# A change to a kernel

A Trainium2 kernel in raw Bass. Each change is traced through the code before it is run; then its result is given, and at the end why.

## The inputs

The reference program's inputs, by name, type and shape:

~~~text
x: float32 [4096, 128]
adj: float32 [4096, 4096]
L0_gnn_context: float32 [4096, 256]
L0_gnn_W_common: float32 [128, 256]
L0_gnn_w_left: float32 [128]
L0_gnn_b_left: float32 []
L0_gnn_w_right: float32 [128]
L0_gnn_b_right: float32 []
L0_ffn_Wr: float32 [128, 8]
L0_ffn_br: float32 [8]
L0_ffn_ln_g: float32 [8, 128]
L0_ffn_ln_b: float32 [8, 128]
L0_ffn_W1: float32 [8, 128, 512]
L0_ffn_b1: float32 [8, 512]
L0_ffn_W2: float32 [8, 512, 128]
L0_ffn_b2: float32 [8, 128]
~~~

## The kernel

This version passes the check below. Parts that the changes do not touch are left out, as marked.

~~~python
import concourse.bass as bass
from concourse import mybir
from contextlib import ExitStack
FP32 = mybir.dt.float32
FP32R = mybir.dt.float32r
U32 = mybir.dt.uint32
ALU = mybir.AluOpType
BF16 = mybir.dt.bfloat16
I32 = mybir.dt.int32
ACT = mybir.ActivationFunctionType
AX_X = mybir.AxisListType.X
P = 128
N = 4096
D = 128
T = N // P
KC = 256 // P
IT = 4
G = T // IT
GI = IT * P
JC = 512
C = N // JC
JB = JC // P
RING = 4
NB = N // P
E = 8
H = 512
HB = H // P
DA = D + 1
SLOPE = 0.2
EPS = 1e-5
DEEP = 4
POST_T, POST_TWIN, POST_EXP = 11, 14, 18
POST_OWN = 49
PW = D + 2
TR = 2 * P
REGION = N + TR
NT = 40
PADS = E * REGION
SPARE = NT - 2 * N // TR
class Count:
    def __init__(self, engine, sem):
        self.engine, self.sem, self.base, self.n = engine, sem, 0, 0
    def __call__(self, instruction):
        instruction.then_inc(self.sem, 1)
        self.n += 1
        self.wait()
    def mark(self, instruction):
        instruction.then_inc(self.sem, 1)
        self.n += 1
    def wait(self):
        self.engine.wait_ge(self.sem, self.base + self.n)
    def enter(self, i, per_step):
        self.outside, self.per_step = self.base + self.n, per_step
        self.base, self.n = self.outside + i * per_step, 0
    def leave(self, steps):
        assert self.n == self.per_step, (self.n, self.per_step)
        self.base, self.n = self.outside + steps * self.per_step, 0
def build(nc, x, adj, context, W_common, w_left, b_left, w_right, b_right,
          Wr, br, ln_g, ln_b, W1, b1, W2, b2, out):
    ctx = ExitStack()
    with ctx:
        def sb(name, shape, dt=FP32):
            return ctx.enter_context(nc.sbuf_tensor(name, shape, dt))
        def sem(name):
            return ctx.enter_context(nc.semaphore(name))
        routed_rows = nc.dram_tensor("routed_rows", (PADS + SPARE * TR, PW), FP32, kind="Internal").ap()
        results = nc.dram_tensor("results", (2 * N + (E + SPARE) * TR, D), FP32, kind="Internal").ap()
        ring = sb("adj_ring", [P, RING, IT, JC])
        mring = sb("mask_ring", [P, RING, IT, JC], BF16)
        xt = sb("x_rows", [P, T, D])
        xh = sb("x_norm_aug", [P, T, DA])
        beta_row = sb("beta_row", [P, GI])
        wide = sb("wide", [P, 2 * E * H])
        ctx_sb = wide[:, :].rearrange("p (t k) -> p t k", t=T)
        w1 = wide[:, 0:E * H]
        w2 = wide[:, E * H:2 * E * H]
        b1c = sb("b1_columns", [P, E * HB])
# ... lines 78 to 81 left out
        ident = sb("ident", [P, P])
        identb = sb("ident_bf16", [P, P], BF16)
        ones = sb("ones", [P, P])
        onesb = sb("ones_bf16", [P, P], BF16)
        before = sb("before", [P, P], BF16)
        diag = sb("diag", [P, IT, P])
        wc_sb = sb("w_common", [P, KC * P])
        wlr = sb("w_left_right", [P, 2])
        wck = sb("w_folded", [P, KC, 2])
        blr = sb("b_left_right", [P, 2])
        ctxT = sb("context_T", [P, 2, IT * P])
        lr = sb("left_right", [P, 2, T])
        rmax = sb("r_max", [P, 4])
        uv = sb("u_v_minus_u", [P, 3, T])
        lR = sb("left_plus_R", [P, T])
        beta = sb("beta", [P, T])
        stats = sb("stats", [P, T, 6])
        ms = sb("mean_scratch", [P, 6, T])
        half = sb("minus_half", [P, T])
# ... lines 101 to 119 left out
        hold = sb("hold", [P, 1])
        dest = sb("dest", [P, T, 2])
        pay = sb("payload", [P, IT, 2, PW])
        padt = sb("padding", [P, 2 * E, PW])
# ... lines 124 to 141 left out
        flat = ring[:].rearrange("p a b c -> p (a b c)")
        w1_hi = flat[:, 0:E * H]
        res = flat.rearrange("p (k t d) -> p k t d", k=2, t=T)
        ps = ctx.enter_context(nc.psum_tensor("psum", [P, 8, 512], FP32))
        SUMS, TURN, Y_T, SMALL = 0, 2, 6, 7
        psH, psX, psY = 0, 4, 6
        ld_small, ld_x, ld_w = sem("ld_small"), [sem("ld_x0"), sem("ld_x1")], sem("ld_w")
        ld_ctx = [sem(f"ld_ctx{k}") for k in range(4)]
        ld_bias = sem("ld_bias")
        adj_ld = [sem(f"adj_loaded{k}") for k in range(RING)]
        consts = sem("consts_ready")
        dve_own, act_own, pool_own, pool_held = sem("dve_own"), sem("act_own"), sem("pool_own"), sem("pool_held")
        folded, folded_sb = sem("folded"), sem("folded_sb")
        ctxT_ps, ctxT_sb, ctxT_used = sem("ctxT_ps"), sem("ctxT_sb"), sem("ctxT_used")
        rowmax, allmax, u_ready, beta_in, beta_ok = (sem(n) for n in ("rowmax", "allmax", "u_ready", "beta_in", "beta_ok"))
        diag_ready, brow_ps = sem("diag_ready"), sem("brow_ps")
        var_ready, rstd_ready = sem("var_ready"), sem("rstd_ready")
# ... lines 159 to 167 left out
        h_ps, h_gelu, spares_set, spares_out = sem("h_ps"), sem("h_gelu"), sem("spares_set"), sem("spares_out")
# ... lines 169 to 173 left out
        context_v = context.rearrange("(t p) k -> p t k", p=P)
        x_v = x.rearrange("(t p) d -> p t d", p=P)
        def steps(engine, body, own=None, per_step=0):
            for q in range(4):
                body(0, q)
# ... lines 179 to 187 left out
        def exists(h, q):
            return not (isinstance(h, int) and not 0 <= 4 * h + q < NT)
        block = ctx.enter_context(nc.Block())
        @block.sync
        def _(sp):
            def load(g, c):
                sp.dma_start(ring[:, c % RING], adj_v[g, c]).then_inc(adj_ld[c % RING], 16)
            sp.dma_start(wlr[:, 0:1], w_left.rearrange("(h o) -> h o", o=1)).then_inc(ld_small, 16)
            sp.dma_start(wlr[:, 1:2], w_right.rearrange("(h o) -> h o", o=1)).then_inc(ld_small, 16)
            sp.dma_start(wc_sb[:], W_common).then_inc(ld_small, 16)
            for col, b in ((0, b_left), (1, b_right)):
                sp.dma_start(blr[:, col:col + 1], b.rearrange("(a o) -> a o", a=1).broadcast_to([P, 1])).then_inc(ld_small, 16)
            for k in range(4):
                sp.dma_start(ctx_sb[:, 8 * k:8 * k + 8], context_v[:, 8 * k:8 * k + 8]).then_inc(ld_ctx[k], 16)
            for k in range(2):
                sp.dma_start(xt[:, 16 * k:16 * k + 16], x_v[:, 16 * k:16 * k + 16]).then_inc(ld_x[k], 16)
            for c in range(RING):
                load(0, c)
            sp.wait_ge(spares_set, 1)
            sp.dma_start(routed_rows[PADS:PADS + SPARE * TR].rearrange("(j p) w -> p j w", p=P), padt[:]).then_inc(spares_out, 16)
            def loads(g, last):
                for c in range(C - RING if last else C):
                    sp.wait_ge(tested, g * C + (c + 1))
                    load(g + (1 if c >= C - RING else 0), (c + RING) % C)
            loads(0, False)
            sp.wait_ge(ctxT_ps, T // 2)
            sp.dma_start(w1.rearrange("p (e h) -> p e h", e=E), W1.rearrange("e d h -> d e h")).then_inc(ld_w, 16)
            sp.dma_start(w2.rearrange("p (e k d) -> p e k d", e=E, k=HB), W2.rearrange("e (k p) d -> p e k d", p=P)).then_inc(ld_w, 16)
            with sp.Fori(1, G - 1) as g:
                loads(g, False)
            loads(G - 1, True)
            sp.wait_ge(table_ok, 1)
            for e in range(E):
                at = sp.value_load(pad_at[0:1, e:e + 1], min_val=e * REGION, max_val=e * REGION + N)
                sp.dma_start(routed_rows[bass.ds(at, TR)].rearrange("(a p) w -> p a w", p=P), padt[:, 2 * e:2 * e + 2]).then_inc(pads_out, 16)
            sp.wait_ge(pads_out, 16 * E)
            sp.wait_ge(scattered, 16 * 2 * T)
            def rows_in(h, q):
                if not (isinstance(h, int) and h == 0):
                    sp.wait_ge(row_info, 4 * h + (q - 3))
                at = sp.value_load(table[0:1, 1, bass.ds(4 * h + q, 1)], min_val=0, max_val=PADS + (SPARE - 1) * TR)
                sp.dma_start(xs[:, q], routed_rows[bass.ds(at, TR)].rearrange("(a p) w -> p a w", p=P)).then_inc(xs_ld[q], 16)
            steps(sp, rows_in)
            for q in range(4):
                sp.wait_ge(sent[q], 32 * (NT // 4))
            for k in range(4):
                for o in range(2):
                    sp.dma_start(res[:, o, 8 * k:8 * k + 8],
                                 results[o * N + k * 8 * P:o * N + (k + 1) * 8 * P].rearrange("(t p) d -> p t d", p=P)).then_inc(res_ld[k], 16)
            for k in range(4):
                sp.wait_ge(summed, k + 1)
                sp.dma_start(out_v[:, 8 * k:8 * k + 8], res[:, 0, 8 * k:8 * k + 8]).then_inc(stored, 16)
            sp.wait_ge(stored, 16 * 4)
        @block.gpsimd
        def _(pool):
            own = Count(pool, pool_own)
            for c, (s, n) in enumerate(((masked, DEEP), (p_free, DEEP), (turned, DEEP * JB), (sums_free, 1))):
                nc.gpsimd.memset(held[:, c + 1:c + 2], 0.0).then_inc(s, n)
            nc.gpsimd.memset(ones[:], 1.0).then_inc(pool_own, 1)
            own.n += 1
            own.mark(nc.gpsimd.memset(onesb[:], 1.0))
            own(nc.gpsimd.memset(padt[:], 0.0))
            for dst, src, op in ((ident, ones, ALU.is_equal), (identb, onesb, ALU.is_equal)):
                nc.gpsimd.affine_select(out=dst[:], in_=src[:], compare_op=op, fill=0.0, base=0,
                                        pattern=[[-1, P]], channel_multiplier=1).then_inc(consts, 1)
            nc.gpsimd.memset(half[:], -0.5).then_inc(consts, 1)
            nc.gpsimd.affine_select(out=before[:], in_=onesb[:], compare_op=ALU.is_gt, fill=0.0, base=0,
                                    pattern=[[1, P]], channel_multiplier=-1).then_inc(consts, 1)
            nc.gpsimd.memset(xh[:, :, D:DA], 1.0).then_inc(consts, 1)
            for t, pattern, base, mult in ((iota8[:], [[1, E]], 0, 0), (region0[:], [[REGION, E]], 0, 0), (carry[:], [[REGION, E]], 0, 0),
                                           (kk[:], [[1, NT]], 0, 0)):
                nc.gpsimd.iota(t, pattern=pattern, base=base, channel_multiplier=mult,
                               allow_small_or_imprecise_dtypes=True).then_inc(consts, 1)
            nc.gpsimd.iota(dest[:], pattern=[[P, T], [N, 2]], base=0, channel_multiplier=1,
                           allow_small_or_imprecise_dtypes=True).then_inc(consts, 1)
            pool.dma_start(wr_sb[:], Wr).then_inc(ld_bias, 16)
            with nc.allow_non_contiguous_dma(reason="1024 elements each"):
                pool.dma_start(gcol[:], ln_g.rearrange("e d -> d e")).then_inc(ld_bias, 16)
                pool.dma_start(bcol[:], ln_b.rearrange("e d -> d e")).then_inc(ld_bias, 16)
            pool.dma_start(br_row[:], br.rearrange("(a e) -> a e", a=1).broadcast_to([P, E])).then_inc(ld_bias, 16)
            pool.dma_start(b2_row[:], b2.rearrange("(a e) d -> a (e d)", a=1).broadcast_to([P, E * D])).then_inc(ld_bias, 16)
            with nc.allow_non_contiguous_dma(reason="4096 elements"):
                pool.dma_start(b1c[:].rearrange("p (e j) -> p e j", e=E), b1.rearrange("e (j p) -> p e j", p=P)).then_inc(ld_bias, 16)
            nc.gpsimd.iota(padt[:, :, D], pattern=[[P, 2 * E]], base=2 * N + TR * E, channel_multiplier=1,
                           allow_small_or_imprecise_dtypes=True).then_inc(spares_set, 1)
            pool.wait_ge(rowmax, 1)
            nc.gpsimd.partition_all_reduce(rmax[:, 1:2], rmax[:, 0:1], P, bass.bass_isa.ReduceOp.max).then_inc(allmax, 1)
            pool.wait_ge(consts, 3)
            def diagonal(g):
                nc.gpsimd.tensor_tensor(diag[:], ident[:].unsqueeze(1).broadcast_to([P, IT, P]),
                                        beta[:, bass.ds(IT * g, IT)].unsqueeze(2).broadcast_to([P, IT, P]), ALU.mult).then_inc(diag_ready, 1)
            pool.wait_ge(var_ready, 1)
            nc.gpsimd.tensor_tensor(ms[:, 5, 0:16], ms[:, 4, 0:16], half[:, 0:16], ALU.pow).then_inc(rstd_ready, 1)
            pool.wait_ge(beta_ok, 1)
            diagonal(0)
            pool.wait_ge(var_ready, 2)
            nc.gpsimd.tensor_tensor(ms[:, 5, 16:32], ms[:, 4, 16:32], half[:, 0:16], ALU.pow).then_inc(rstd_ready, 1)
            def carry_wait(done):
                pool.wait_ge(pool_held, done + 1)
                nc.gpsimd.tensor_tensor(held[:, 0:1], held[:, 0:1], held[:, 0:1], ALU.mult).then_inc(pool_held, 1)
            nc.gpsimd.memset(held[:, 0:1], 0.0).then_inc(pool_held, 1)
            def next_diagonal(g):
                pool.wait_ge(brow_ps, g + 1)
                diagonal(g + 1)
            def post(g):
                for k in range(2):
                    pool.wait_ge(var_ready, 2 * g + (k + 3))
                    nc.gpsimd.tensor_tensor(ms[:, 5, 0:IT], ms[:, 4, 0:IT], half[:, 0:IT], ALU.pow).then_inc(rstd_ready, 1)
                pool.wait_ge(xn_ready, g + 1)
                nc.gpsimd.tensor_copy(pay[:, :, :, D], dest[:, bass.ds(IT * g, IT)]).then_inc(pay_ready, 1)
                pool.wait_ge(pay_ready, 2 * g + 2)
                pool.wait_ge(slot_ok, g + 1)
                carry_wait(g)
                for i in range(IT):
                    for k in range(2):
                        pool.indirect_dma_start(out=routed_rows, out_offset=bass.IndirectOffsetOnAxis(ap=slot[:, i, k:k + 1], axis=0),
                                                in_=pay[:, i, k], in_offset=None).then_inc(scattered, 16)
                pool.wait_ge(scattered, 16 * 2 * IT * (g + 1))
            next_diagonal(0)
            pool.wait_ge(spares_out, 16)
            nc.gpsimd.iota(padt[:, :, D], pattern=[[P, 2 * E]], base=2 * N, channel_multiplier=1,
                           allow_small_or_imprecise_dtypes=True).then_inc(consts, 1)
            with pool.Fori(1, G - 1) as g:
                next_diagonal(g)
# ... lines 312 to 314 left out
            def send(h, q):
                pool.wait_ge(y_gated, 4 * h + (q + 1))
                carry_wait(4 * h + (q + G))
                for a in range(2):
                    pool.indirect_dma_start(out=results, out_offset=bass.IndirectOffsetOnAxis(ap=dq[:, q, a:a + 1], axis=0),
                                            in_=yo[:, q, a], in_offset=None).then_inc(sent[q], 16)
            steps(pool, send)
        @block.scalar
        def _(act):
            own = Count(act, act_own)
            for n in range(T // 2):
                act.wait_ge(ctxT_ps, n + 1)
                if n >= 2:
                    act.wait_ge(ctxT_used, n - 1)
                nc.scalar.activation(ctxT[:, n % 2], ps[:, 5 + n % 2], ACT.Copy).then_inc(ctxT_sb, 1)
            act.wait_ge(allmax, 2)
            nc.scalar.activation(uv[:, 0], lr[:, 1], ACT.Exp, bias=rmax[:, 2:3]).then_inc(u_ready, 1)
            nc.scalar.activation(uv[:, 1], lr[:, 1], ACT.Exp, bias=rmax[:, 3:4], scale=SLOPE).then_inc(u_ready, 1)
            act.wait_ge(beta_in, 1)
            nc.scalar.activation(beta[:], lR[:], ACT.Exp, scale=SLOPE - 1.0).then_inc(beta_ok, 1)
            act.wait_ge(u_ready, 3)
            def save_sums(g):
                act.wait_ge(p_free, g * NB + (NB + DEEP))
                nc.scalar.activation(gsum[:].rearrange("p (a b) d -> p a (b d)", a=2),
                                     ps[:, SUMS:SUMS + 2, 0:2 * DA], ACT.Copy).then_inc(sums_free, 1)
            def post_T(g):
                act.wait_ge(yT_ps, g + 1)
                nc.scalar.activation(yT[:], ps[:, Y_T], ACT.Copy).then_inc(yT_sb, 1)
            def post_twin(g):
                act.wait_ge(xn_ready, g + 1)
                nc.scalar.activation(pay[:, :, 1, 0:D], pay[:, :, 0, 0:D], ACT.Copy).then_inc(pay_ready, 1)
            def post_exp(g):
                act.wait_ge(lg_in, g + 1)
                nc.scalar.activation(lg[:], lgs[:], ACT.Exp).then_inc(lg_exp, 1)
            def group(g, before_it):
                act.wait_ge(brow_ps, g + 1)
                act.wait_ge(masked, g * NB + DEEP)
                own(nc.scalar.activation(beta_row[:], ps[:, SMALL], ACT.Copy))
                for b in range(NB):
                    if before_it:
                        if b == 2:
                            save_sums(g - 1)
                        if b == POST_T:
                            post_T(g - 1)
                        if b == POST_TWIN:
                            post_twin(g - 1)
                        if b == POST_EXP:
                            post_exp(g - 1)
                    act.wait_ge(masked, g * NB + (b + 1))
                    nc.scalar.activation(tbuf[:, b % DEEP], beta_row[:], ACT.Relu, bias=uv[:, 2, b:b + 1],
                                         scale=uv[:, 1, b:b + 1]).then_inc(t_ready, 1)
# ... lines 366 to 378 left out
            def turn_out(h, q):
                if not (isinstance(h, int) and 4 * h + q < 2):
                    act.wait_ge(h_ps, 4 * h + (q - 1))
                act.wait_ge(x_turned, 4 * h + (q + 1))
                nc.scalar.activation(xT_hi[:, q % 2], ps[:, psX + q % 2, 0:TR], ACT.Copy).then_inc(xT_sb, 1)
            def gelu(h, q):
                e = act.value_load(table[0:1, 0, bass.ds(4 * h + q, 1)], min_val=0, max_val=E - 1)
                if not (isinstance(h, int) and 4 * h + q < 2):
                    act.wait_ge(y_ps, 4 * h + (q - 1))
                act.wait_ge(h_ps, 4 * h + (q + 1))
                for j in range(HB):
                    last = nc.scalar.activation(hT[:, q % 2, j], ps[:, psH + 2 * (q % 2) + j // 2, (j % 2) * TR:(j % 2 + 1) * TR],
                                                ACT.Gelu, bias=b1c[:, bass.ds(e * HB + j, 1)])
                last.then_inc(h_gelu, 1)
            act.wait_ge(bias_ready, 1)
            act.wait_ge(table_ok, 1)
            turn_out(0, 0)
            turn_out(0, 1)
            def step(h, q):
                gelu(h, q)
                if exists(h, q + 2):
                    turn_out(h + (q + 2) // 4, (q + 2) % 4)
            steps(act, step)
        @block.vector
        def _(dve):
            own = Count(dve, dve_own)
            def centre(a, n):
                v = [stats[:, a:a + n, k] for k in range(6)]
                m = [ms[:, k, a:a + n] for k in range(6)]
                own.mark(nc.vector.tensor_tensor(m[0], v[1], v[4], ALU.add))
                own.mark(nc.vector.tensor_tensor(m[1], v[1], v[4], ALU.subtract))
                own(nc.vector.tensor_tensor(m[2], v[2], v[5], ALU.add))
                own.mark(nc.vector.tensor_scalar(m[3], m[0], 0.5, None, ALU.mult))
                own(nc.vector.tensor_tensor(m[5], m[1], m[1], ALU.mult))
                own(nc.vector.scalar_tensor_tensor(m[0], m[5], D / 4.0, m[2], ALU.mult, ALU.add))
                nc.vector.tensor_scalar(m[4], m[0], 1.0 / D, EPS, ALU.mult, ALU.add).then_inc(var_ready, 1)
            dve.wait_ge(folded, 1)
            nc.vector.tensor_copy(wck[:].rearrange("p k o -> p (k o)"), ps[:, 1, 0:2 * KC]).then_inc(folded_sb, 1)
            def stats_of(k):
                dve.wait_ge(ld_x[k], 16)
                for t in range(16 * k, 16 * k + 16):
                    own.mark(nc.vector.bn_stats(stats[:, t], xt[:, t]))
                own.wait()
                centre(16 * k, 16)
            def normal(k):
                dve.wait_ge(rstd_ready, k + 1)
                for t in range(16 * k, 16 * k + 16):
                    own.mark(nc.vector.tensor_scalar(xh[:, t, 0:D], xt[:, t], ms[:, 3, t:t + 1], ms[:, 5, t:t + 1],
                                                     ALU.subtract, ALU.mult))
            stats_of(0)
            dve.wait_ge(ctxT_used, T // 2)
            dve.wait_ge(ld_small, 5 * 16)
            for o in (1, 0):
                own.mark(nc.vector.tensor_scalar(lr[:, o], ps[:, 0, 0:2 * T].rearrange("p (t o) -> p o t", o=2)[:, o],
                                                 blr[:, o:o + 1], None, ALU.add))
            own.wait()
            nc.vector.tensor_reduce(rmax[:, 0:1], lr[:, 1], AX_X, ALU.max).then_inc(rowmax, 1)
            dve.wait_ge(allmax, 1)
            own.mark(nc.vector.tensor_scalar(rmax[:, 2:3], rmax[:, 1:2], -1.0, None, ALU.mult))
            nc.vector.tensor_scalar(rmax[:, 3:4], rmax[:, 1:2], -SLOPE, None, ALU.mult).then_inc(allmax, 1)
            nc.vector.tensor_scalar(lR[:], lr[:, 0], rmax[:, 1:2], 0.0, ALU.add, ALU.max).then_inc(beta_in, 1)
            dve.wait_ge(u_ready, 1)
            nc.vector.tensor_scalar(uv[:, 2], uv[:, 0], -1.0, None, ALU.mult).then_inc(u_ready, 1)
            def test(g, c):
                dve.wait_ge(adj_ld[c % RING], 16 * (g * (C // RING) + (c // RING + 1)))
                dve.wait_ge(turned, g * NB + (c + 1) * JB)
                nc.vector.tensor_scalar(mring[:, c % RING], ring[:, c % RING], 0.0, None, ALU.is_gt).then_inc(tested, 1)
            test(0, 0)
            normal(0)
            stats_of(1)
            normal(1)
            own.wait()
            def post_residual(g):
                rows = bass.ds(IT * g, IT)
                dve.wait_ge(sums_free, g + 2)
                own(nc.vector.reciprocal(rden[:], gsum[:, :, D]))
                own(nc.vector.tensor_tensor(y1[:], gsum[:, :, 0:D], rden[:].unsqueeze(2).broadcast_to([P, IT, D]), ALU.mult))
                own(nc.vector.scalar_tensor_tensor(xt[:, rows], y1[:], 0.0, xt[:, rows], ALU.max, ALU.add))
                nc.vector.memset(hold[:], 0.0)
                for i in range(IT):
                    own.mark(nc.vector.bn_stats(stats[:, i], xt[:, IT * g + i]))
                own.wait()
                centre(0, IT)
            def post_norm(g):
                dve.wait_ge(rstd_ready, 2 * g + 3)
                for i in range(IT):
                    own.mark(nc.vector.tensor_scalar(y1[:, i], xt[:, IT * g + i], ms[:, 3, i:i + 1], ms[:, 5, i:i + 1],
                                                     ALU.subtract, ALU.mult))
                own.wait()
                nc.vector.memset(hold[:], 0.0).then_inc(y_ready, 1)
                for i in range(IT):
                    own.mark(nc.vector.bn_stats(stats[:, i], y1[:, i]))
                own.wait()
                centre(0, IT)
            def post_tokens(g):
                dve.wait_ge(rstd_ready, 2 * g + 4)
                for i in range(IT):
                    own.mark(nc.vector.tensor_scalar(pay[:, i, 0, 0:D], y1[:, i], ms[:, 3, i:i + 1], ms[:, 5, i:i + 1],
                                                     ALU.subtract, ALU.mult))
                own.wait()
                nc.vector.memset(hold[:], 0.0).then_inc(xn_ready, 1)
            def post_logits(g):
                dve.wait_ge(lg_ps, g + 1)
                own(nc.vector.tensor_tensor(lg[:], ps[:, SMALL, 0:IT * E].rearrange("p (i e) -> p i e", i=IT),
                                            br_row[:].unsqueeze(1).broadcast_to([P, IT, E]), ALU.add))
                own(nc.vector.tensor_reduce(rden[:], lg[:], AX_X, ALU.max))
                nc.vector.tensor_tensor(lgs[:], lg[:], rden[:].unsqueeze(2).broadcast_to([P, IT, E]), ALU.subtract).then_inc(lg_in, 1)
            def post_top(g):
                dve.wait_ge(lg_exp, g + 1)
                nc.vector.memset(hold[:], 0.0)
                for i in range(IT):
                    own.mark(nc.vector.max(top[:, i], lg[:, i]))
                own.wait()
                nc.vector.memset(hold[:], 0.0)
                for i in range(IT):
# ... lines 494 to 496 left out
                own(nc.vector.tensor_tensor(chosen[:], iota8[:].unsqueeze(1).unsqueeze(1).broadcast_to([P, IT, 2, E]),
                                            topi[:, :, 0:2].unsqueeze(3).broadcast_to([P, IT, 2, E]), ALU.is_equal))
                nc.vector.tensor_tensor(either[:], chosen[:, :, 0], chosen[:, :, 1], ALU.add).then_inc(either_ok, 1)
                own.mark(nc.vector.tensor_tensor(pay[:, :, :, D + 1], top[:, :, 0:2],
                                                 rden[:].unsqueeze(2).broadcast_to([P, IT, 2]), ALU.mult))
            def post_slots(g):
                dve.wait_ge(rank_ps, g + 1)
                own(nc.vector.tensor_tensor(place[:], ps[:, SMALL, 64:64 + IT * E].rearrange("p (i e) -> p i e", i=IT),
                                            carry[:].unsqueeze(1).broadcast_to([P, IT, E]), ALU.add))
                own.mark(nc.vector.tensor_tensor(carry[:], carry[:], ps[:, SMALL, 64 + IT * E:64 + IT * E + E], ALU.add))
                own(nc.vector.tensor_tensor(picked[:], chosen[:], place[:].unsqueeze(2).broadcast_to([P, IT, 2, E]), ALU.mult))
                own(nc.vector.tensor_reduce(slotf[:], picked[:], AX_X, ALU.add))
                nc.vector.tensor_copy(slot[:], slotf[:]).then_inc(slot_ok, 1)
            def group(g, first, last):
                for b in range(NB):
                    if b % JB == 0 and not (last and b == NB - JB):
                        test(g + (1 if b == NB - JB else 0), (b // JB + 1) % C)
                    if not first:
                        if b == 4:
                            post_residual(g - 1)
                        if b == 6:
                            post_norm(g - 1)
                        if b == 9:
                            post_tokens(g - 1)
                        if b == 13:
                            post_logits(g - 1)
                        if b == 17:
                            post_top(g - 1)
                        if b == 23:
                            post_slots(g - 1)
                    dve.wait_ge(turned, g * NB + (b + 1 + DEEP * JB))
                    dve.wait_ge(t_ready, g * NB + (b + 1))
                    dve.wait_ge(p_free, g * NB + (b + 1))
                    nc.vector.scalar_tensor_tensor(pbuf[:, b % DEEP], tbuf[:, b % DEEP], uv[:, 0, b:b + 1],
                                                   ps[:, TURN + b % DEEP].bitcast(BF16)[:, 0:GI],
                                                   ALU.add, ALU.mult).then_inc(masked, 1)
            dve.wait_ge(ld_bias, 6 * 16)
            dve.wait_ge(consts, 10)
            group(0, True, False)
            with dve.Fori(1, G - 1) as g:
                own.enter(g - 1, POST_OWN)
                group(g, False, False)
                own.leave(G - 2)
            group(G - 1, False, True)
            post_residual(G - 1)
            dve.wait_ge(lnb_ps, 1)
            nc.vector.tensor_tensor(b1c[:], b1c[:], ps[:, SMALL, 256:256 + E * HB], ALU.add).then_inc(bias_ready, 1)
            for e in range(E):
                at = slice(e * H, (e + 1) * H)
                nc.vector.tensor_scalar(w1[:, at], w1[:, at], gcol[:, e:e + 1], None, ALU.mult).then_inc(w1_here, 1)
            post_norm(G - 1)
            post_tokens(G - 1)
# ... lines 549 to 564 left out
            for k in range(2):
                own.mark(nc.vector.tensor_reduce(tab[:, k], cmp[:, k].rearrange("p e n -> p n e"), AX_X, ALU.add))
            own.wait()
            own.mark(nc.vector.scalar_tensor_tensor(tab[:, 2], kk[:], float(TR), tab[:, 1], ALU.mult, ALU.add))
            own(nc.vector.tensor_scalar(table[:, 0], tab[:, 0], float(E - 1), None, ALU.min))
            nc.vector.tensor_copy(table[:, 1], tab[:, 2]).then_inc(table_ok, 1)
            def fetch_w1(h, q):
                e = dve.value_load(table[0:1, 0, bass.ds(4 * h + q, 1)], min_val=0, max_val=E - 1)
                if not (isinstance(h, int) and 4 * h + q < 2):
                    dve.wait_ge(h_ps, 4 * h + (q - 1))
                nc.vector.tensor_copy(w1e[:, q % 2, 0], w1_hi[:, bass.ds(e * H, H)])
                nc.vector.tensor_copy(w1e[:, q % 2, 1], w1[:, bass.ds(e * H, H)]).then_inc(w1_there, 1)
            def low_part(h, q):
                dve.wait_ge(xT_sb, 4 * h + (q + 1))
                nc.vector.tensor_tensor(xT_lo[:, q % 2], ps[:, psX + q % 2, 0:TR], xT_hi[:, q % 2].bitcast(FP32), ALU.subtract).then_inc(x_low, 1)
            def info(h, q):
                if not (isinstance(h, int) and h == 0):
                    dve.wait_ge(sent[q], 32 * h)
                dve.wait_ge(xs_ld[q], 16 * h + 16)
                nc.vector.tensor_copy(dq[:, q], xs[:, q, :, D])
                nc.vector.tensor_copy(gq[:, q], xs[:, q, :, D + 1]).then_inc(row_info, 1)
            def out_y(h, q):
                e = dve.value_load(table[0:1, 0, bass.ds(4 * h + q, 1)], min_val=0, max_val=E - 1)
                dve.wait_ge(row_info, 4 * h + (q + 1))
                dve.wait_ge(y_ps, 4 * h + (q + 1))
                own(nc.vector.tensor_tensor(yb[:, q % 2], ps[:, psY + q % 2, 0:2 * D].rearrange("p (a d) -> p a d", a=2),
                                            b2_row[:, bass.ds(e * D, D)].unsqueeze(1).broadcast_to([P, 2, D]), ALU.add))
                nc.vector.tensor_tensor(yo[:, q], yb[:, q % 2], gq[:, q].unsqueeze(2).broadcast_to([P, 2, D]), ALU.mult).then_inc(y_gated, 1)
            for e in range(E):
                at = slice(e * H, (e + 1) * H)
                dve.wait_ge(w1_high, e + 1)
                nc.vector.tensor_tensor(w1[:, at].bitcast(FP32R), w1[:, at], w1_hi[:, at], ALU.subtract).then_inc(w1_split, 1)
            dve.wait_ge(w1_split, E)
            for q in range(2):
                fetch_w1(0, q)
                low_part(0, q)
            def step(h, q):
                info(h, q)
                if exists(h, q - 1):
                    out_y(h - (1 if q == 0 else 0), (q - 1) % 4)
                if exists(h, q + 2):
                    fetch_w1(h + (q + 2) // 4, (q + 2) % 4)
                    low_part(h + (q + 2) // 4, (q + 2) % 4)
            steps(dve, step, own, 1)
            out_y(NT // 4 - 1, 3)
            for k in range(4):
                at = slice(8 * k, 8 * k + 8)
                dve.wait_ge(res_ld[k], 32)
                own(nc.vector.tensor_tensor(res[:, 0, at], res[:, 0, at], res[:, 1, at], ALU.add))
                nc.vector.tensor_tensor(res[:, 0, at], res[:, 0, at], xt[:, at], ALU.add).then_inc(summed, 1)
        @block.tensor
        def _(pe):
            pe.wait_ge(ld_small, 5 * 16)
            for k in range(KC):
                last = nc.tensor.matmul(ps[:, 1, 2 * k:2 * k + 2], wc_sb[:, k * P:(k + 1) * P], wlr[:], start=True, stop=True)
            last.then_inc(folded, 1)
            pe.wait_ge(folded_sb, 1)
            pe.wait_ge(consts, 2)
            def context_dot(n):
                pe.wait_ge(ctxT_sb, n + 1)
                for i in range(2):
                    for k in range(KC):
                        last = nc.tensor.matmul(ps[:, 0, 2 * (2 * n + i):2 * (2 * n + i) + 2],
                                                ctxT[:, n % 2, (2 * i + k) * P:(2 * i + k + 1) * P], wck[:, k],
                                                start=(k == 0), stop=(k == KC - 1))
                last.then_inc(ctxT_used, 1)
            for n in range(T // 2):
                if n % 4 == 0:
                    pe.wait_ge(ld_ctx[n // 4], 16)
                if n >= 2:
                    pe.wait_ge(ctxT_sb, n - 1)
                for i in range(2):
                    for k in range(KC):
                        last = nc.tensor.transpose(ps[:, 5 + n % 2, (2 * i + k) * P:(2 * i + k + 1) * P],
                                                   ctx_sb[:, 2 * n + i, k * P:(k + 1) * P], ident[:])
                last.then_inc(ctxT_ps, 1)
                if n:
                    context_dot(n - 1)
            context_dot(T // 2 - 1)
            def beta_rows(g):
                pe.wait_ge(diag_ready, g + 1)
                nc.tensor.matmul(ps[:, SMALL], ones[:], diag[:].rearrange("p a b -> p (a b)"), start=True, stop=True).then_inc(brow_ps, 1)
            def turn(g, b):
                c = b // JB
                if b % JB == 0:
                    pe.wait_ge(tested, g * C + (c + 1))
                pe.wait_ge(masked, g * NB + (b + 1))
                for i in range(IT):
                    last = nc.tensor.transpose(ps[:, TURN + b % DEEP].bitcast(BF16)[:, i * P:(i + 1) * P],
                                               mring[:, c % RING, i, (b % JB) * P:(b % JB + 1) * P], identb[:])
                last.then_inc(turned, 1)
            def add_up(g, b):
                pe.wait_ge(masked, g * NB + (b + 1 + DEEP))
                if b == 0:
                    pe.wait_ge(sums_free, g + 1)
                for i in range(IT):
                    at = ps[:, SUMS + i // 2, (i % 2) * DA:(i % 2 + 1) * DA]
                    last = nc.tensor.matmul(at, pbuf[:, b % DEEP, i * P:(i + 1) * P], xh[:, b],
                                            start=(b == 0 and i % 2 == 0), stop=(b == NB - 1), skip_group_check=True)
                last.then_inc(p_free, 1)
            def post_T(g):
                pe.wait_ge(y_ready, g + 1)
                for i in range(IT):
                    last = nc.tensor.transpose(ps[:, Y_T, i * P:(i + 1) * P], y1[:, i], ident[:])
                last.then_inc(yT_ps, 1)
            def post_logits(g):
                pe.wait_ge(yT_sb, g + 1)
                for i in range(IT):
                    last = nc.tensor.matmul(ps[:, SMALL, i * E:(i + 1) * E], yT[:, i * P:(i + 1) * P], wr_sb[:], start=True, stop=True)
                last.then_inc(lg_ps, 1)
            def post_ranks(g):
                pe.wait_ge(either_ok, g + 1)
                for i in range(IT + 1):
                    at = ps[:, SMALL, 64 + i * E:64 + (i + 1) * E]
                    parts = [(onesb, j) for j in range(i)] + ([(before, i)] if i < IT else [])
                    for n, (m, j) in enumerate(parts):
                        last = nc.tensor.matmul(at, m[:], either[:, j], start=(n == 0), stop=(n == len(parts) - 1))
                last.then_inc(rank_ps, 1)
            def group(g, first, last):
                for b in range(NB):
                    if not (last and b + 2 >= NB):
                        turn(g + (1 if b + 2 >= NB else 0), (b + 2) % NB)
                    add_up(g, b)
                    if not first:
                        if b == 8:
                            post_T(g - 1)
                        if b == 11:
                            post_logits(g - 1)
                        if b == 20:
                            post_ranks(g - 1)
                    if b == 28 and not last:
                        beta_rows(g + 1)
                    if last and b >= NB - E:
                        fold(b - (NB - E))
            def fold(e):
                if e == 0:
                    pe.wait_ge(ld_w, 32)
                for j in range(HB):
                    last = nc.tensor.matmul(ps[:, SMALL, 256 + e * HB + j:256 + e * HB + j + 1],
                                            w1[:, e * H + j * P:e * H + (j + 1) * P], bcol[:, e:e + 1], start=True, stop=True)
                if e == E - 1:
                    last.then_inc(lnb_ps, 1)
# ... lines 707 to 716 left out
            def rows_T(h, q):
                pe.wait_ge(xs_ld[q], 16 * h + 16)
                if not (isinstance(h, int) and 4 * h + q < 2):
                    pe.wait_ge(x_low, 4 * h + (q - 1))
                for a in range(2):
                    last = nc.tensor.transpose(ps[:, psX + q % 2, a * P:(a + 1) * P], xs[:, q, a, 0:D], ident[:])
                last.then_inc(x_turned, 1)
            def up(h, q):
                pe.wait_ge(w1_there, 4 * h + (q + 1))
                pe.wait_ge(x_low, 4 * h + (q + 1))
                if not (isinstance(h, int) and 4 * h + q < 2):
                    pe.wait_ge(h_gelu, 4 * h + (q - 1))
                for j in range(HB):
                    at = ps[:, psH + 2 * (q % 2) + j // 2, (j % 2) * TR:(j % 2 + 1) * TR]
                    for n, (part, rows) in enumerate(((0, xT_hi), (0, xT_lo), (1, xT_hi))):
                        last = nc.tensor.matmul(at, w1e[:, q % 2, part, j * P:(j + 1) * P], rows[:, q % 2],
                                                start=(n == 0), stop=(n == 2))
                last.then_inc(h_ps, 1)
            def down(h, q):
                e = pe.value_load(table[0:1, 0, bass.ds(4 * h + q, 1)], min_val=0, max_val=E - 1)
                pe.wait_ge(h_gelu, 4 * h + (q + 1))
                if not (isinstance(h, int) and 4 * h + q < 2):
                    pe.wait_ge(y_gated, 4 * h + (q - 1))
                for a in range(2):
                    for j in range(HB):
                        last = nc.tensor.matmul(ps[:, psY + q % 2, a * D:(a + 1) * D], hT[:, q % 2, j, a * P:(a + 1) * P],
                                                w2[:, bass.ds(e * H + j * D, D)], start=(j == 0), stop=(j == HB - 1))
                last.then_inc(y_ps, 1)
# ... lines 745 to 748 left out
            def step(h, q):
                if exists(h, q + 2):
                    rows_T(h + (q + 2) // 4, (q + 2) % 4)
                if exists(h, q + 1):
                    up(h + (q + 1) // 4, (q + 1) % 4)
                down(h, q)
            steps(pe, step)
_INS = ['x', 'adj', 'L0_gnn_context', 'L0_gnn_W_common', 'L0_gnn_w_left', 'L0_gnn_b_left', 'L0_gnn_w_right',
        'L0_gnn_b_right', 'L0_ffn_Wr', 'L0_ffn_br', 'L0_ffn_ln_g', 'L0_ffn_ln_b', 'L0_ffn_W1', 'L0_ffn_b1',
        'L0_ffn_W2', 'L0_ffn_b2']
def kernel(**inputs):
# ... lines 760 to 764 left out
    for name in _INS:
# ... lines 766 to 769 left out
        args.append(nc.dram_tensor(f"in_{name}", a.shape, mybir.dt.from_np(a.dtype), kind="ExternalInput").ap())
    args.append(nc.dram_tensor("out", (N, D), FP32, kind="ExternalOutput").ap())
# ... lines 772 to 775 left out
~~~

## The check

Each version is built for the chip and then run in the instruction-level simulator with its race detector on. The run must end, and the outputs must be finite and agree with the reference within bounds. A version can fail by a data race, a semaphore race, a deadlock, NaN or inf, wrong values, a read of memory that it has not written, or a refusal by the build. The simulator fills memory that was never written with NaN and refuses most reads of bytes that still belong to an earlier tile.

## Change 1, to the kernel above

~~~diff
--- before.py
+++ after.py
@@ -28,6 +28,9 @@
 DA = D + 1
 SLOPE = 0.2
 EPS = 1e-5
+CT = 4
+PAIRS = 6
+XT = 8
 DEEP = 4
 POST_T, POST_TWIN, POST_EXP = 11, 14, 18
 POST_OWN = 49
@@ -68,7 +71,8 @@
         ring = sb("adj_ring", [P, RING, IT, JC])
         mring = sb("mask_ring", [P, RING, IT, JC], BF16)
         xt = sb("x_rows", [P, T, D])
-        xh = sb("x_norm_aug", [P, T, DA])
+        xh_all = sb("x_norm_aug", [P, T, DA + 1])
+        xh = xh_all[:, :, 0:DA]
         beta_row = sb("beta_row", [P, GI])
         wide = sb("wide", [P, 2 * E * H])
         ctx_sb = wide[:, :].rearrange("p (t k) -> p t k", t=T)
@@ -88,6 +92,8 @@
         wc_sb = sb("w_common", [P, KC * P])
         wlr = sb("w_left_right", [P, 2])
         wck = sb("w_folded", [P, KC, 2])
+        wrows = sb("w_folded_rows", [P, 2, KC * P])
+        junk = sb("products", [P, KC * P])
         blr = sb("b_left_right", [P, 2])
         ctxT = sb("context_T", [P, 2, IT * P])
         lr = sb("left_right", [P, 2, T])
@@ -145,11 +151,11 @@
         ps = ctx.enter_context(nc.psum_tensor("psum", [P, 8, 512], FP32))
         SUMS, TURN, Y_T, SMALL = 0, 2, 6, 7
         psH, psX, psY = 0, 4, 6
-        ld_small, ld_x, ld_w = sem("ld_small"), [sem("ld_x0"), sem("ld_x1")], sem("ld_w")
-        ld_ctx = [sem(f"ld_ctx{k}") for k in range(4)]
+        ld_small, ld_x, ld_w = sem("ld_small"), [sem(f"ld_x{k}") for k in range(T // XT)], sem("ld_w")
+        ld_ctx = [sem(f"ld_ctx{k}") for k in range(T // CT)]
         ld_bias = sem("ld_bias")
         adj_ld = [sem(f"adj_loaded{k}") for k in range(RING)]
-        consts = sem("consts_ready")
+        consts, rows_sb, dots = sem("consts_ready"), sem("folded_rows_sb"), sem("dots")
         dve_own, act_own, pool_own, pool_held = sem("dve_own"), sem("act_own"), sem("pool_own"), sem("pool_held")
         folded, folded_sb = sem("folded"), sem("folded_sb")
         ctxT_ps, ctxT_sb, ctxT_used = sem("ctxT_ps"), sem("ctxT_sb"), sem("ctxT_used")
@@ -197,12 +203,24 @@
             sp.dma_start(wc_sb[:], W_common).then_inc(ld_small, 16)
             for col, b in ((0, b_left), (1, b_right)):
                 sp.dma_start(blr[:, col:col + 1], b.rearrange("(a o) -> a o", a=1).broadcast_to([P, 1])).then_inc(ld_small, 16)
-            for k in range(4):
-                sp.dma_start(ctx_sb[:, 8 * k:8 * k + 8], context_v[:, 8 * k:8 * k + 8]).then_inc(ld_ctx[k], 16)
-            for k in range(2):
-                sp.dma_start(xt[:, 16 * k:16 * k + 16], x_v[:, 16 * k:16 * k + 16]).then_inc(ld_x[k], 16)
-            for c in range(RING):
-                load(0, c)
+            def context_in(k):
+                at = slice(CT * k, CT * (k + 1))
+                sp.dma_start(ctx_sb[:, at], context_v[:, at]).then_inc(ld_ctx[k], 16)
+            def x_in(k):
+                at = slice(XT * k, XT * (k + 1))
+                sp.dma_start(xt[:, at], x_v[:, at]).then_inc(ld_x[k], 16)
+            for k in (0, 3, 1, 4):
+                context_in(k)
+            x_in(0)
+            for k in (2, 5, 6, 7):
+                context_in(k)
+            load(0, 0)
+            x_in(1)
+            load(0, 1)
+            x_in(2)
+            load(0, 2)
+            x_in(3)
+            load(0, 3)
             sp.wait_ge(spares_set, 1)
             sp.dma_start(routed_rows[PADS:PADS + SPARE * TR].rearrange("(j p) w -> p j w", p=P), padt[:]).then_inc(spares_out, 16)
             def loads(g, last):
@@ -210,7 +228,8 @@
                     sp.wait_ge(tested, g * C + (c + 1))
                     load(g + (1 if c >= C - RING else 0), (c + RING) % C)
             loads(0, False)
-            sp.wait_ge(ctxT_ps, T // 2)
+            sp.wait_ge(ctxT_ps, PAIRS)
+            sp.wait_ge(dots, 1)
             sp.dma_start(w1.rearrange("p (e h) -> p e h", e=E), W1.rearrange("e d h -> d e h")).then_inc(ld_w, 16)
             sp.dma_start(w2.rearrange("p (e k d) -> p e k d", e=E, k=HB), W2.rearrange("e (k p) d -> p e k d", p=P)).then_inc(ld_w, 16)
             with sp.Fori(1, G - 1) as g:
@@ -260,6 +279,21 @@
                                allow_small_or_imprecise_dtypes=True).then_inc(consts, 1)
             nc.gpsimd.iota(dest[:], pattern=[[P, T], [N, 2]], base=0, channel_multiplier=1,
                            allow_small_or_imprecise_dtypes=True).then_inc(consts, 1)
+            nc.gpsimd.iota(padt[:, :, D], pattern=[[P, 2 * E]], base=2 * N + TR * E, channel_multiplier=1,
+                           allow_small_or_imprecise_dtypes=True).then_inc(spares_set, 1)
+            def x_rstd(k):
+                pool.wait_ge(var_ready, k + 1)
+                at = slice(XT * k, XT * (k + 1))
+                nc.gpsimd.tensor_tensor(ms[:, 5, at], ms[:, 4, at], half[:, at], ALU.pow).then_inc(rstd_ready, 1)
+            pool.wait_ge(consts, 3)
+            x_rstd(0)
+            pool.wait_ge(rowmax, 1)
+            nc.gpsimd.partition_all_reduce(rmax[:, 1:2], rmax[:, 0:1], P, bass.bass_isa.ReduceOp.max).then_inc(allmax, 1)
+            def diagonal(g):
+                nc.gpsimd.tensor_tensor(diag[:], ident[:].unsqueeze(1).broadcast_to([P, IT, P]),
+                                        beta[:, bass.ds(IT * g, IT)].unsqueeze(2).broadcast_to([P, IT, P]), ALU.mult).then_inc(diag_ready, 1)
+            pool.wait_ge(beta_ok, 1)
+            diagonal(0)
             pool.dma_start(wr_sb[:], Wr).then_inc(ld_bias, 16)
             with nc.allow_non_contiguous_dma(reason="1024 elements each"):
                 pool.dma_start(gcol[:], ln_g.rearrange("e d -> d e")).then_inc(ld_bias, 16)
@@ -268,20 +302,8 @@
             pool.dma_start(b2_row[:], b2.rearrange("(a e) d -> a (e d)", a=1).broadcast_to([P, E * D])).then_inc(ld_bias, 16)
             with nc.allow_non_contiguous_dma(reason="4096 elements"):
                 pool.dma_start(b1c[:].rearrange("p (e j) -> p e j", e=E), b1.rearrange("e (j p) -> p e j", p=P)).then_inc(ld_bias, 16)
-            nc.gpsimd.iota(padt[:, :, D], pattern=[[P, 2 * E]], base=2 * N + TR * E, channel_multiplier=1,
-                           allow_small_or_imprecise_dtypes=True).then_inc(spares_set, 1)
-            pool.wait_ge(rowmax, 1)
-            nc.gpsimd.partition_all_reduce(rmax[:, 1:2], rmax[:, 0:1], P, bass.bass_isa.ReduceOp.max).then_inc(allmax, 1)
-            pool.wait_ge(consts, 3)
-            def diagonal(g):
-                nc.gpsimd.tensor_tensor(diag[:], ident[:].unsqueeze(1).broadcast_to([P, IT, P]),
-                                        beta[:, bass.ds(IT * g, IT)].unsqueeze(2).broadcast_to([P, IT, P]), ALU.mult).then_inc(diag_ready, 1)
-            pool.wait_ge(var_ready, 1)
-            nc.gpsimd.tensor_tensor(ms[:, 5, 0:16], ms[:, 4, 0:16], half[:, 0:16], ALU.pow).then_inc(rstd_ready, 1)
-            pool.wait_ge(beta_ok, 1)
-            diagonal(0)
-            pool.wait_ge(var_ready, 2)
-            nc.gpsimd.tensor_tensor(ms[:, 5, 16:32], ms[:, 4, 16:32], half[:, 0:16], ALU.pow).then_inc(rstd_ready, 1)
+            for k in range(1, T // XT):
+                x_rstd(k)
             def carry_wait(done):
                 pool.wait_ge(pool_held, done + 1)
                 nc.gpsimd.tensor_tensor(held[:, 0:1], held[:, 0:1], held[:, 0:1], ALU.mult).then_inc(pool_held, 1)
@@ -291,7 +313,7 @@
                 diagonal(g + 1)
             def post(g):
                 for k in range(2):
-                    pool.wait_ge(var_ready, 2 * g + (k + 3))
+                    pool.wait_ge(var_ready, 2 * g + (T // XT + k + 1))
                     nc.gpsimd.tensor_tensor(ms[:, 5, 0:IT], ms[:, 4, 0:IT], half[:, 0:IT], ALU.pow).then_inc(rstd_ready, 1)
                 pool.wait_ge(xn_ready, g + 1)
                 nc.gpsimd.tensor_copy(pay[:, :, :, D], dest[:, bass.ds(IT * g, IT)]).then_inc(pay_ready, 1)
@@ -322,7 +344,9 @@
         @block.scalar
         def _(act):
             own = Count(act, act_own)
-            for n in range(T // 2):
+            act.wait_ge(folded, 2)
+            nc.scalar.activation(wrows[:].rearrange("p o k -> p (o k)"), ps[:, 4], ACT.Copy).then_inc(rows_sb, 1)
+            for n in range(PAIRS):
                 act.wait_ge(ctxT_ps, n + 1)
                 if n >= 2:
                     act.wait_ge(ctxT_used, n - 1)
@@ -416,20 +440,32 @@
             nc.vector.tensor_copy(wck[:].rearrange("p k o -> p (k o)"), ps[:, 1, 0:2 * KC]).then_inc(folded_sb, 1)
             def stats_of(k):
                 dve.wait_ge(ld_x[k], 16)
-                for t in range(16 * k, 16 * k + 16):
+                for t in range(XT * k, XT * (k + 1)):
                     own.mark(nc.vector.bn_stats(stats[:, t], xt[:, t]))
                 own.wait()
-                centre(16 * k, 16)
+                centre(XT * k, XT)
             def normal(k):
                 dve.wait_ge(rstd_ready, k + 1)
-                for t in range(16 * k, 16 * k + 16):
+                for t in range(XT * k, XT * (k + 1)):
                     own.mark(nc.vector.tensor_scalar(xh[:, t, 0:D], xt[:, t], ms[:, 3, t:t + 1], ms[:, 5, t:t + 1],
                                                      ALU.subtract, ALU.mult))
-            stats_of(0)
-            dve.wait_ge(ctxT_used, T // 2)
+                own.wait()
+            dve.wait_ge(rows_sb, 1)
+            for t in range(2 * PAIRS, T):
+                if t == 20:
+                    stats_of(0)
+                if t % CT == 0:
+                    dve.wait_ge(ld_ctx[t // CT], 16)
+                for o in range(2):
+                    own(nc.vector.scalar_tensor_tensor(junk[:], ctx_sb[:, t], 1.0, wrows[:, o], ALU.mult, ALU.mult,
+                                                       accum_out=lr[:, o, t:t + 1]))
+            nc.vector.memset(hold[:], 0.0).then_inc(dots, 1)
+            dve.wait_ge(ctxT_used, PAIRS)
             dve.wait_ge(ld_small, 5 * 16)
             for o in (1, 0):
-                own.mark(nc.vector.tensor_scalar(lr[:, o], ps[:, 0, 0:2 * T].rearrange("p (t o) -> p o t", o=2)[:, o],
+                own.mark(nc.vector.tensor_scalar(lr[:, o, 2 * PAIRS:T], lr[:, o, 2 * PAIRS:T], blr[:, o:o + 1], None, ALU.add))
+                own.mark(nc.vector.tensor_scalar(lr[:, o, 0:2 * PAIRS],
+                                                 ps[:, 0, 0:4 * PAIRS].rearrange("p (t o) -> p o t", o=2)[:, o],
                                                  blr[:, o:o + 1], None, ALU.add))
             own.wait()
             nc.vector.tensor_reduce(rmax[:, 0:1], lr[:, 1], AX_X, ALU.max).then_inc(rowmax, 1)
@@ -445,9 +481,6 @@
                 nc.vector.tensor_scalar(mring[:, c % RING], ring[:, c % RING], 0.0, None, ALU.is_gt).then_inc(tested, 1)
             test(0, 0)
             normal(0)
-            stats_of(1)
-            normal(1)
-            own.wait()
             def post_residual(g):
                 rows = bass.ds(IT * g, IT)
                 dve.wait_ge(sums_free, g + 2)
@@ -460,7 +493,7 @@
                 own.wait()
                 centre(0, IT)
             def post_norm(g):
-                dve.wait_ge(rstd_ready, 2 * g + 3)
+                dve.wait_ge(rstd_ready, 2 * g + (T // XT + 1))
                 for i in range(IT):
                     own.mark(nc.vector.tensor_scalar(y1[:, i], xt[:, IT * g + i], ms[:, 3, i:i + 1], ms[:, 5, i:i + 1],
                                                      ALU.subtract, ALU.mult))
@@ -471,7 +504,7 @@
                 own.wait()
                 centre(0, IT)
             def post_tokens(g):
-                dve.wait_ge(rstd_ready, 2 * g + 4)
+                dve.wait_ge(rstd_ready, 2 * g + (T // XT + 2))
                 for i in range(IT):
                     own.mark(nc.vector.tensor_scalar(pay[:, i, 0, 0:D], y1[:, i], ms[:, 3, i:i + 1], ms[:, 5, i:i + 1],
                                                      ALU.subtract, ALU.mult))
@@ -511,6 +544,11 @@
                 for b in range(NB):
                     if b % JB == 0 and not (last and b == NB - JB):
                         test(g + (1 if b == NB - JB else 0), (b // JB + 1) % C)
+                    if first:
+                        if b in (0, 5, 10):
+                            stats_of(b // 5 + 1)
+                        if b in (3, 8, 13):
+                            normal(b // 5 + 1)
                     if not first:
                         if b == 4:
                             post_residual(g - 1)
@@ -530,9 +568,9 @@
                     nc.vector.scalar_tensor_tensor(pbuf[:, b % DEEP], tbuf[:, b % DEEP], uv[:, 0, b:b + 1],
                                                    ps[:, TURN + b % DEEP].bitcast(BF16)[:, 0:GI],
                                                    ALU.add, ALU.mult).then_inc(masked, 1)
+            group(0, True, False)
             dve.wait_ge(ld_bias, 6 * 16)
             dve.wait_ge(consts, 10)
-            group(0, True, False)
             with dve.Fori(1, G - 1) as g:
                 own.enter(g - 1, POST_OWN)
                 group(g, False, False)
@@ -618,6 +656,10 @@
             for k in range(KC):
                 last = nc.tensor.matmul(ps[:, 1, 2 * k:2 * k + 2], wc_sb[:, k * P:(k + 1) * P], wlr[:], start=True, stop=True)
             last.then_inc(folded, 1)
+            for o in range(2):
+                last = nc.tensor.matmul(ps[:, 4, o * KC * P:(o + 1) * KC * P], wlr[:, o:o + 1].broadcast_to([P, P]), wc_sb[:],
+                                        start=True, stop=True)
+            last.then_inc(folded, 1)
             pe.wait_ge(folded_sb, 1)
             pe.wait_ge(consts, 2)
             def context_dot(n):
@@ -628,9 +670,9 @@
                                                 ctxT[:, n % 2, (2 * i + k) * P:(2 * i + k + 1) * P], wck[:, k],
                                                 start=(k == 0), stop=(k == KC - 1))
                 last.then_inc(ctxT_used, 1)
-            for n in range(T // 2):
-                if n % 4 == 0:
-                    pe.wait_ge(ld_ctx[n // 4], 16)
+            for n in range(PAIRS):
+                if n % 2 == 0:
+                    pe.wait_ge(ld_ctx[2 * n // CT], 16)
                 if n >= 2:
                     pe.wait_ge(ctxT_sb, n - 1)
                 for i in range(2):
@@ -640,7 +682,7 @@
                 last.then_inc(ctxT_ps, 1)
                 if n:
                     context_dot(n - 1)
-            context_dot(T // 2 - 1)
+            context_dot(PAIRS - 1)
             def beta_rows(g):
                 pe.wait_ge(diag_ready, g + 1)
                 nc.tensor.matmul(ps[:, SMALL], ones[:], diag[:].rearrange("p a b -> p (a b)"), start=True, stop=True).then_inc(brow_ps, 1)
~~~

### Trace

1. Hunks in order.
 - Constants CT=4, PAIRS=6, XT=8.
 - `xh` becomes a view of `xh_all` [P, 32, 130].
 - New `wrows` [P,2,256] and `junk` [P,256].
 - `ld_x` has 4 semaphores, `ld_ctx` has 8; new `rows_sb`, `dots`.
 - SP: loads reordered; the `w1`/`w2` load waits `ctxT_ps` 6 and `dots` 1.
 - Pool: the `spares_set` iota, `x_rstd(0)`, the all-reduce and `diagonal(0)` move ahead of the bias DMAs; `x_rstd(1..3)` come after; the `post` wait count changes.
 - ACT: bank 4 to `wrows`; 6 pairs.
 - DVE: dot products for tiles 12..31; stats and normals by 8 tiles, three of them inside group 0; waits on `ld_bias` and `consts` move after group 0.
 - PE: two matmuls into bank 4; 6 pairs.

2. Space and views. Growth is 128 + 2048 + 1024 = 3200 bytes per partition. Several allocations are left out, so the total cannot be formed. `xh[:, b]`, `xh[:, t, 0:D]` and `xh[:, :, D:DA]` index a view with row step 130; each row keeps 129 adjacent floats. Printed uses are legal. Eight more semaphores stay small against the 256 on the core, of which some are reserved.

3. New matmuls. `wlr[:, o:o+1].broadcast_to([P, P])` is stationary [128,128], moving `wc_sb[:]` is [128,256], and the output is `ps[:, 4, o*256:(o+1)*256]`. Row m of the output is the sum over p of wlr[p,o]·wc[p,n], the same on every partition. The existing fold gives the same vector as columns. 2·256 = 512 fp32 fills one bank. Does the second `start=True` spoil the first? The Trainium skill's PSUM page says it clears bits, not data, and each group is one matmul, so nothing is lost. Both inputs are covered by `pe.wait_ge(ld_small, 5 * 16)`.

4. Counting `folded`. PE raises it to 1 after the column fold and to 2 after the row fold. DVE waits 1, ACT waits 2. One engine increments, and the TensorE page states that matmuls complete in program order. Each wait has one meaning.

5. Bank 4 reuse. TURN + b % 4 covers banks 2..5, so `turn(0, 2)` writes bank 4. Is ACT's read finished? ACT increments `rows_sb` with that read, DVE passes `dve.wait_ge(rows_sb, 1)` before `test(0, 0)`, and PE waits `tested` 1 before any turn. Ordered. Context transposes use banks 5 and 6, so neither engine meets the other in bank 4. DVE's read of bank 1 runs beside writes to bank 4: different banks.

6. Context pairs. n = 0, 2, 4 wait `ld_ctx[2n // 4]` = 0, 1, 2, covering tiles 0..3, 4..7, 8..11. DVE takes t = 12..31 and waits `ld_ctx[3]`..`ld_ctx[7]` at t = 12, 16, 20, 24, 28. Every tile has its load wait. PE and ACT both run 6 trips; `ctxT_used` ends at 6, which DVE waits. The bias add reads `ps[:, 0, 0:24]`, 12 tiles by 2.

7. Dots. `scalar_tensor_tensor(junk, ctx_sb[:, t], 1.0, wrows[:, o], mult, mult, accum_out=lr[:, o, t:t+1])` forms products of 256 values and an accumulator column. Each is wrapped in `own(...)`, so the next `junk` write and the bias add follow completion. Does the accumulator add? No printed line gives its reduction; a sum is the form that needs no operator beyond the two elementwise ones, but this remains a residual risk. Both SBUF tensor inputs start at partition 0, so the VectorE quadrant hazard is absent.

8. Overwriting `wide`. The SP load of `w1` destroys `ctx_sb`. Readers are the PE transposes (`ctxT_ps` 6) and DVE dots, finished before `nc.vector.memset(hold[:], 0.0).then_inc(dots, 1)` since each dot waited. Both are awaited. `loads(0, False)` before it needs `tested` 8, which group 0 reaches without any weight.

9. Stats and normals. `stats_of(k)` waits `ld_x[k]`, covering tiles 8k..8k+7. k = 0 runs at t == 20; k = 1, 2, 3 at b = 0, 5, 10; normals 1, 2, 3 at b = 3, 8, 13, each ending in `own.wait()`. Does PE read a row tile too early? `add_up(0, 8)` waits masked 13 = 4 preset + 9, hence DVE's b = 8, after `normal(1)` at b = 3. Tile 16 needs b = 16, after 8; tile 24 needs b = 24, after 13. All ordered.

10. Counts downstream. `var_ready` and `rstd_ready` now reach 4 before posts. Pool waits 2g+5 and 2g+6; `post_norm` waits 2g+5, `post_tokens` 2g+6. For g = 0 these are 5 and 6, the fifth and sixth centres. Matches. POST_OWN stays 49 because the added Count uses lie before `own.enter`; group 0 is outside the Fori.

11. The removed wait order. `dve.wait_ge(consts, 10)` used to stand before group 0. Who now orders Pool's `memset(xh[:, :, D:DA], 1.0)`, the fifth `consts` increment, before `add_up(0, 0)`? PE itself waits only 2. Pool issues that memset before `x_rstd(0)`. DVE's `normal(0)` waits `rstd_ready` 1, and its later `masked` increment releases PE. The GPSIMD page says consecutive instructions are no barrier between cores, yet each core goes on only after its own share, and completion needs every core with writes landed. So completion of `x_rstd(0)` implies every core had finished the memset, though the race detector must accept that same-engine order. On DVE it accepts the same form: `info` increments only after the second copy while `dq` is read on Pool. `half` is covered by `pool.wait_ge(consts, 3)`.

12. Other users of the moved waits. `iota8`, `carry`, `br_row`, `gcol` and `wr_sb` are used in posts, which start in group 1, after both waits. PE's `post_logits(0)` follows `y_ready` 1 from group 1. Pool's `dest` is read after `xn_ready` 1. The 10 increments are 2+1+1+1+4+1, and the eleventh comes later on the same engine, so the wait keeps its meaning.

13. Cycles. Pool stops at `x_rstd(0)` until t == 20 on DVE, which needs only loads and `rows_sb`. Then `rowmax`, `beta_ok` and `diagonal(0)` follow without needing the bias DMAs. `x_rstd(1)` needs DVE's b = 0 `stats_of(1)`, placed before that trip's waits. `normal(1)` at b = 3 needs that, and Pool is free to serve it. `next_diagonal(0)` now follows `x_rstd(3)`, fed at b = 10; PE asks for it at b == 28. ACT needs `folded` 2, which PE raises before waiting `folded_sb`. No cycle. `spares_set` comes early, so SP is not held.

14. Scratch overlap. `centre(8k, 8)` writes `ms[:, :, 8k:8k+8]`; Pool's earlier writes of row 5 are of disjoint blocks. Post's `centre(0, IT)` comes after `normal(3)` completed. Closed.

15. Weighing. No fault follows from the printed lines. The riskiest new access is PE's read of the ones column of `xh`, closed by `dve.wait_ge(rstd_ready, k + 1)` through Pool's per-core order. The accumulator's reduction and the unprinted allocations remain as lesser doubts. The forecast is that the version should pass.

Verdict before the run: it passes the check (chance of passing: 77 in 100).

### Result

The version passed the check.

## Why change 1 passed

A near version failed with a data race:

~~~text
RaceCondition: Single-core race (core 0)
READ(minus_half) without proper synchronization with prior op WRITE(minus_half) which is Pool instruction #15, but this READ is only synchronized with Pool instructions through #11.
Prior Instruction I-543 :  PL Memset out=[dt.float32@minus_half_set:[[32, 128], [1, 32]]] mode=Const constant=3204448256  update:S[consts_ready]++1
Current Instruction I-553 :  PL TensorTensor wait:S[var_ready]>=1 out=[dt.float32@mean_scratch_set+160:[[192, 128], [1, 8]]] in=[dt.float32@mean_scratch_set+128:[[192, 128], [1, 8]], dt.float32@minus_half_set:[[32, 128], [1, 8]]] op=AluOpType.pow  update:S[rstd_ready]++1
~~~

From that version to this one:

~~~diff
--- before.py
+++ after.py
@@ -286,8 +286,8 @@
                 at = slice(XT * k, XT * (k + 1))
                 nc.gpsimd.tensor_tensor(ms[:, 5, at], ms[:, 4, at], half[:, at], ALU.pow).then_inc(rstd_ready, 1)
+            pool.wait_ge(consts, 3)
             x_rstd(0)
             pool.wait_ge(rowmax, 1)
             nc.gpsimd.partition_all_reduce(rmax[:, 1:2], rmax[:, 0:1], P, bass.bass_isa.ReduceOp.max).then_inc(allmax, 1)
-            pool.wait_ge(consts, 3)
             def diagonal(g):
                 nc.gpsimd.tensor_tensor(diag[:], ident[:].unsqueeze(1).broadcast_to([P, IT, P]),
~~~

The easiest break is the first power on Pool. The change moves `x_rstd(0)` ahead of the all-reduce, so it comes soon after `nc.gpsimd.memset(half[:], -0.5)`, whose increment of `consts` is the third, after the two `affine_select` increments. The power reads `half[:, at]`. What keeps it right is `pool.wait_ge(consts, 3)`, placed just before `x_rstd(0)`.

In the near version that wait stood after the all-reduce. The power then waited only `var_ready`, which DVE raises without reading `half`. The message names exactly this pair: memset I-543 and TensorTensor I-553, with the read "only synchronized with Pool instructions through #11" while the write is #15. The rule comes from the message: program order on Pool does not order a later instruction's read after an earlier write; a wait that covers the write, or an explicit drain, is needed. The kernel before the change had the wait ahead of its first power too. The effect of the near version on a chip is not run.

The ones column of `xh` is different: Pool's `rstd_ready` increment, DVE's wait and `masked` lead from a later Pool instruction to PE, and the checker accepted that chain.

The trace in hindsight. Step 11 decided it with "`half` is covered by `pool.wait_ge(consts, 3)`": `half` is the third increment. Step 15 nevertheless named the ones column as riskiest.

Step 12 is false where it counts `gcol` among the tensors used in posts (`wr_sb` is one, in PE's `post_logits`): `gcol` is read by the DVE loop that scales `w1`, after `post_residual(G - 1)` and still behind the `ld_bias` wait.

Step 13 is false where it says that `stats_of(1)` is "placed before that trip's waits": at b = 0 `test(0, 1)` comes first and waits `adj_ld[1]` and `turned` 8. The first needs only a load and the second is met by the preset of 16, so there is still no cycle.

Step 7 rested on a guess that `accum_out` gives a sum; the pass settles that in the simulator, along with the unformed space total of step 2. Step 11's doubt whether the detector accepts the chain to the ones column is settled for the simulator only.

To carry over. When a Pool instruction is moved earlier, list each constant that Pool itself wrote and check that the wait that covers that write moved ahead of the instruction as well. An increment that only another engine raises does not stand in for it unless that engine had waited, directly or through others, on the write or on a later Pool compute instruction.
